# A change to a kernel

A Trainium2 kernel in raw Bass. Each change is traced through the code before it is run; then its result is given, and at the end why.

## The inputs

From the reference program:

~~~python
kernel_name = 'mk_hybrid_d1_jaxref_r8_621e21'
~~~

The reference program's inputs, by name, type and shape:

~~~text
L0_attn_a_q: float32 [4, 1024, 128]
L0_attn_a_w_qs: float32 [128, 1024]
L0_attn_a_w_ks: float32 [128, 1024]
L0_attn_a_w_vs: float32 [128, 1024]
L0_attn_a_w_rel_pos_k: float32 [192, 1024]
L0_attn_a_rel_embed_bias: float32 [1, 8, 1, 128]
L0_attn_a_rel_pos_bias: float32 [1, 8, 1, 128]
L0_attn_a_w_out: float32 [1024, 128]
L0_attn_a_b_out: float32 [128]
L0_attn_b_Wq: float32 [128, 128]
L0_attn_b_bq: float32 [128]
L0_attn_b_Wk: float32 [128, 8]
L0_attn_b_bk: float32 [8]
L0_attn_b_Wv: float32 [128, 8]
L0_attn_b_bv: float32 [8]
L0_attn_b_Wo: float32 [128, 128]
L0_attn_b_bo: float32 [128]
L0_ffn_Wg: float32 [8, 128]
L0_ffn_W1: float32 [8, 512, 128]
L0_ffn_b1: float32 [8, 512]
L0_ffn_Wo: float32 [128, 256]
L0_ffn_bo: float32 [128]
~~~

## The kernel

This version passes the check below. Parts that the changes do not touch are left out, as marked.

~~~python
import math
from contextlib import ExitStack
import numpy as np
import concourse.bass as bass
from concourse import mybir
from concourse.alu_op_type import AluOpType as ALU
F32 = mybir.dt.float32
F32R = mybir.dt.float32r
U32 = mybir.dt.uint32
I32 = mybir.dt.int32
ACT = mybir.ActivationFunctionType
AX = mybir.AxisListType.X
B, L, D = 4, 1024, 128
NT = B * L // 128
H, DK = 8, 128
NF = 96
E, FH = 8, 256
HB, DB = 16, 8
# ... lines 19 to 23 left out
AHEAD = 15
# ... lines 25 to 33 left out
PARTS = ((0, 1), (2,), (3,))
PT = [2 * L // 128 * len(p) + E - 1 for p in PARTS]
PG = [(t + 3) // 4 for t in PT]
PP = [(t + 1) // 2 for t in PT]
MT = PT[0] + 1
SC = float(DK) ** -0.5
SIGNALS = (
    "const b_masked w1_sub tab_cut m_const "
    "d_w d_tab d_tmask    d_late  d_bias d_wo  d_zero d_wb    d_out "
    "ln_t g_mm prod_mm u_mm ga_mm r_mm s_mm t_mm pv_mm out_mm "
    "m_rmm m_tr m_mm m_ftr m_pmm b_pmm b_vmm b_mmm b_nmt b_smm b_pvmm b_ot0 b_ot1 b_at b_omm "
    "ln_sd g_exp wg_hi ws_hi wc_hi tab_hi u_hi ga_hi xn_hi nat_hi "
# ... lines 46 to 52 stand in the diff
    return lambda b, bank: [("ln_stats", p, b), ("ln_total", p, b), ("ln_scale", p, b, 0), ("ln_turn", p, b, 0, bank),
                            ("ln_scale", p, b, 1), ("ln_turn", p, b, 1, bank)]
def gates(g, b):
    return [(u, g, b) for u in ("gt_logits", "gt_best", "gt_place", "gt_share", "gt_combine")]
def ln_rank(p, b):
    return LN_ORDER.index((p, b))
def at(counts, f, part):
    return sum(counts) * f + sum(counts[:part])
def place(f, b):
    part = [b in p for p in PARTS].index(True)
    return [("m_rank", f, b)] + ([("m_slot", f, part)] if b == PARTS[part][-1] else [])
def disp(f, part):
    return [("m_disp", f, n) for b in PARTS[part] for n in range(8 * b, 8 * b + 8)]
def plan_a():
    ln = splits(0)(0, 6)
# ... lines 68 to 87 left out
        for i, it in enumerate(splits(0)(b, 7) + [("x_bias", b)]):
            extra.setdefault(64 * b - 28 + 2 * i, []).append(it)
        for i, it in enumerate(splits(1)(b - 1, 7) + gates(0, b - 1) + place(0, b - 1)):
            extra.setdefault(64 * b + 6 + i, []).append(it)
    for b, part in ((2, 0), (3, 1)):
        for i, it in enumerate(disp(0, part) + [("m_bias", 0, c) for c in PARTS[part]]):
# ... lines 94 to 96 left out
    for s in range(NTI + 6):
# ... lines 98 to 131 left out
            p += [("tlow", pq, jb), ("pv", pq, ja)]
        p += extra.pop(s, [])
# ... lines 134 to 174 stand in the diff
    for i, m in enumerate(rest):
        r.append(m)
        upto = len(few) * (i + 1) // len(rest)
        r += few[at:upto]
        at = upto
    return r
def plan_b():
    def first(b):
        keys = [[("b_keys", b, half, q) for q in range(4)] for half in range(2)]
        return [("b_in", b, 4, 0), ("b_in", b, 4, 1), ("b_in2", b, 4, 0), ("b_in2", b, 4, 1)] + keys[0] + [
            ("b_in", b, 0, 0), ("b_in", b, 0, 1), ("b_in2", b, 0, 0), ("b_in2", b, 0, 1)] + keys[1] + [("b_vals", b)]
    def prepare(n):
        if n > 15:
            return []
        b, g = n // 4, n % 4
        m = [("b_max", b, g, I, q, part) for I in range(7, -1, -1) for q in range(4) for part in range(1 + I // 4)]
        q = [(u, b, g + 1, half) for u in ("b_in", "b_in2") for half in range(2)] if g < 3 else first(b + 1) if b + 1 < B else []
        return spread(m[:32], q) + m[32:]
    def chain(n):
        b, g = n // 4, n % 4
        m = prepare(n + 1)[:AHEAD]
        k = AHEAD // 3
        return m[:k] + [("b_shift", b, g)] + m[k:2 * k] + [("b_shift2", b, g, 0)] + m[2 * k:] + [("b_shift2", b, g, 1)]
# ... lines 198 to 203 left out
    def finish(n):
# ... lines 205 to 207 left out
        for ch in range(2):
            for J in range(4 * ch + 3, -1, -1):
# ... lines 210 to 212 left out
                pw = w
                prev = [("b_pv", b, g, ch, J)]
# ... lines 215 to 221 stand in the diff
               (3, 2): rows[19:22], (3, 3): rows[22:24]}
    for n in range(16):
# ... lines 224 to 231 left out
        for i, it in enumerate(rows_at.get((b, g), [])):
# ... lines 233 to 235 left out
        side = prepare(n + 1)[AHEAD:] + chain(n + 1) if n < 15 else []
# ... lines 237 to 242 left out
        half = len(side) // 2 if g == 1 else len(side)
        side = spread(side[:half], late, 9) + side[half:] if side else late
# ... lines 245 to 263 left out
class Program:
    def __init__(self, nc, dram):
        self.nc, self.dr = nc, dram
        self.ctx = ExitStack()
        with self.ctx as ctx:
            self.S = {n: ctx.enter_context(nc.semaphore(n)) for n in SIGNALS}
            self.d_x = [ctx.enter_context(nc.semaphore(f"d_x{b}")) for b in range(2)]
            self.d_rout = [ctx.enter_context(nc.semaphore(f"d_rout{i}")) for i in range(4)]
            self.d_rin = [ctx.enter_context(nc.semaphore(f"d_rin{i}")) for i in range(NSP)]
            self.d_copy = [ctx.enter_context(nc.semaphore(f"d_copy{i}")) for i in range(2)]
            self.d_spill = [ctx.enter_context(nc.semaphore(f"d_spill{i}")) for i in range(3)]
            self.d_fetch = [ctx.enter_context(nc.semaphore(f"d_fetch{i}")) for i in range(3)]
            self.d_w1 = [ctx.enter_context(nc.semaphore(f"d_w1_{k}")) for k in range(2)]
# ... lines 277 to 282 stand in the diff
            self.plans = plan_a(), plan_f(0, opening) + attention, plan_f(1, [])
            block = ctx.enter_context(nc.Block())
# ... lines 285 to 289 left out
    def memory(self):
        nc = self.nc
        keep = lambda n, s, d=F32: self.ctx.enter_context(nc.sbuf_tensor(n, s, d))
        self.ps = self.ctx.enter_context(nc.psum_tensor("ps", [128, 8, 512], F32))
        self.x = keep("x", [128, NT, 128])
        self.ident = keep("ident", [128, 128])
        self.iota, self.lowmask = keep("iota", [128, E]), keep("lowmask", [128, 2])
        self.xh, self.xl = keep("p_xh", [128, 2 * L], F32R), keep("p_xl", [128, 2 * L], F32R)
        self.xn = keep("p_xn", [128, 4, 128])
        self.st, self.mv = keep("p_st", [128, 8, 6]), keep("p_mv", [128, B + 1, 8, 2])
        self.ve, self.sd, self.rs = keep("p_ve", [128, 8]), keep("p_sd", [128, 8]), keep("p_rs", [128, B + 1, 8])
# ... lines 301 to 307 left out
        self.Wh, self.Wl = keep("w1h", [128, E, 512], F32R), keep("w1l", [128, E, 512], F32R)
# ... lines 309 to 318 left out
        self.sxh, self.sxl = sb("sxh", [128, 2, 512], F32R), sb("sxl", [128, 2, 512], F32R)
        self.xd = sb("xd", [128, 2, 128])
        self.fbo, self.upper, self.ones = sb("fbo", [128, 128]), sb("upper", [128, 128]), sb("ones", [128, 128])
        self.hot, self.both = sb("hot", [128, 2, NT, E]), sb("both", [128, 9, E])
# ... lines 323 to 325 left out
        self.tio, self.mapf, self.mapi = sb("tio", [128, MT]), sb("mapf", [128, MT]), sb("mapi", [128, 3, MT], I32)
        self.slf, self.slot = sb("slf", [128, 2, NT]), sb("slot", [128, 2, NT], U32)
        self.pw = sb("pw", [128, NT, 2])
        self.xsd = [nc.dram_tensor(f"xsd{i}", (PT[i] * 128, 128), F32, kind="Internal").ap() for i in range(3)]
# ... lines 330 to 354 left out
        self.bwh, self.bwl = sb("wh", [128, 6, 128], F32R), sb("wl", [128, 6, 128], F32R)
# ... lines 356 to 365 left out
        self.pst = self.P[:, 0:2, :].rearrange("p a n -> p (a n)")[:, 0:768].rearrange("p (k n) -> p k n", k=6)
        self.os_, self.brl = sb("os", [128, 2, 512]), sb("rl", [128, 2, 4, 4])
# ... lines 368 to 383 stand in the diff
        self.Q.reverse()
    def bottom_row(self, e, out, name, sem, cs):
        v = self.dr[name][:, cs]
        e.dma_start(out[0:127, :], bass.AP(v.tensor, v.offset, [[0, 127], [1, cs.stop - cs.start]])).then_inc(sem, 16)
        e.dma_start(out[127:128, :], v[1:2, :]).then_inc(sem, 16)
    def sync(self, e):
        S, dr = self.S, self.dr
# ... lines 391 to 400 left out
        e.dma_start(self.f0[:, :], bass.AP(dr["feat0"].tensor, 0, [[0, 128], [1, 96]])).then_inc(S["d_bias"], 16)
# ... lines 402 to 407 left out
        e.dma_start(self.bo[:, :], bass.AP(dr["bo_a"].tensor, 0, [[0, 128], [1, 128]])).then_inc(S["d_late"], 16)
        for u in self.plans[0]:
# ... lines 410 to 441 left out
            elif u[0] == "rin":
# ... lines 443 to 448 left out
                src = bass.AP(self.scr.tensor, (t % 4) * 128 * RW + 127, [[RW - 1, 128], [1, L]])
                e.dma_start(self.sp[:, t % NSP, :], src).then_inc(self.d_rin[t % NSP], 16)
        self.first_attention_done(e)
        for plan in self.plans[1:]:
            for u in plan:
                if u[0] == "m_load":
                    self.load_rows(e, u)
# ... lines 456 to 462 stand in the diff
                    e.dma_start(rows, self.gg[f][:, i % 4, 0:k, :]).then_inc(self.d_gs[i % 4], 16)
        xo = dr["out"].rearrange("(n p) d -> p n d", p=128)
        for b in range(B):
            e.wait_ge(S["m_out"], NT + 8 * b + 8)
            e.dma_start(xo[:, 8 * b:8 * b + 8, :], self.x[:, 8 * b:8 * b + 8, :]).then_inc(S["d_out"], 16)
        e.wait_ge(S["d_out"], 16 * B)
    def load_rows(self, e, u):
        S = self.S
# ... lines 471 to 478 stand in the diff
        e.dma_start(self.sx[:, i % 2, 0:k, :], rows).then_inc(self.d_xs[i % 2], 16)
    def first_attention_done(self, e):
        S = self.S
        e.wait_ge(S["x_add"], NQ)
        e.wait_ge(S["g_done"], B - 1)
        e.wait_ge(S["out_mm"], NQ)
        e.wait_ge(S["g_mm"], B - 1)
        e.wait_ge(S["g_exp"], B - 1)
        for t in range(NTI - 4, NTI):
            e.wait_ge(self.d_rout[t % 4], 16 * (t // 4 + 1))
    def gpsimd(self, e):
        S = self.S
        cond = dict(pattern=[[-1, 128]], channel_multiplier=1, base=0)
        e.memset(self.ident[:, :], 0.0).then_inc(S["const"], 1)
# ... lines 493 to 498 left out
        for k, n in enumerate((128, NFB)):
            e.wait_ge(S["tab_hi"], k + 1)
            e.tensor_scalar(self.raw[k], self.raw[k], self.tmask[0:n, 2 * k + 1:2 * k + 2], None, ALU.mult).then_inc(
# ... lines 502 to 504 left out
        for k in range(-1, E):
            if k > 0:
                e.wait_ge(S["w1_lo"], k)
# ... lines 508 to 517 left out
        for i, n0, n in ((0, 0, B * L), (0, B * L, PT[0] * 128 - B * L), (1, 0, PT[1] * 128), (2, 0, PT[2] * 128)):
            e.dma_start(self.xsd[i][n0:n0 + n, :], self.dr["q"][0:n, :]).then_inc(S["d_zero"], 16)
        e.wait_ge(S["w1_lo"], E + 1)
        e.dma_start(self.fbo[:, :], bass.AP(self.dr["bo_f"].tensor, 0, [[0, 128], [1, 128]])).then_inc(S["d_zero"], 16)
# ... lines 522 to 534 left out
        for u in self.plans[1]:
# ... lines 536 to 544 left out
            elif u[0] == "b_load":
# ... lines 546 to 549 left out
                e.dma_start(self.bvo[:, :], bass.AP(dr["bvo_b"].tensor, 0, [[0, 128], [1, 136]])).then_inc(S["d_wb"], 16)
# ... lines 551 to 554 left out
            elif u[0] == "b_zero":
                if u[1]:
                    e.wait_ge(S["m_ftr"], NT)
                    e.wait_ge(S["m_pmm"], NT)
# ... lines 559 to 561 left out
        for u in self.plans[2]:
            self.gpsimd_routed(e, u)
    def gpsimd_routed(self, e, u):
# ... lines 565 to 579 stand in the diff
            if n == 8 * PARTS[part][0]:
                end = at(PP, f, part + 1)
                for p in range(end - 4, end):
                    e.wait_ge(self.d_gs[p % 4], 16 * (p // 4 + 1))
            if i >= 3:
                e.wait_ge(S["m_sum"], i - 2)
            for k in range(2):
                e.indirect_dma_start(self.gb[f][:, i % 3, k, :], None, self.gsd[part],
                                     bass.IndirectOffsetOnAxis(self.slot[:, k, n:n + 1], 0)).then_inc(self.d_gath[i % 3], 16)
    def tensor(self, e):
        self.bank_free = {}
        self.expert = [e.alloc_register(f"expert{i}") for i in range(16)]
# ... lines 592 to 595 left out
    def tensor_side(self, e, u):
        S, ps, free = self.S, self.ps, self.bank_free
        if u[0] == "ln_turn":
            _, p, b, half, bank = u
            n = 2 * ln_rank(p, b) + half + 1
            if n == 1:
                e.wait_ge(S["const"], 2)
# ... lines 603 to 610 stand in the diff
            _, g, b = u
            n = 4 * g + b + 1
            if n == 1:
                e.wait_ge(S["wg_lo"], 1)
            e.wait_ge(S["xn_lo"], 2 * ln_rank(2 * g + 1, b) + 2)
            e.wait_ge(*free[7])
            for k in range(8):
                cs = slice(L * (b % 2) + 128 * k, L * (b % 2) + 128 * k + 128)
                i = mm3(e, ps[:, 7, 8 * k:8 * k + 8], self.xh[:, cs], self.xl[:, cs], self.wgh[:, :], self.wgl[:, :])
            i.then_inc(S["g_mm"], 1)
# ... lines 621 to 626 stand in the diff
            _, f, b = u
            r = B * f + b + 1
            if r == 1:
                e.wait_ge(S["m_const"], 4)
            e.wait_ge(S["m_hot"], r)
# ... lines 632 to 638 left out
        elif u[0] == "m_turn":
            _, f, part, g, bank = u
            i = at(PG, f, part) + g
            e.wait_ge(self.d_xs[i % 2], 16 * (i // 2 + 1))
            e.wait_ge(*free[bank])
            for k in range(min(4, PT[part] - 4 * g)):
                m = e.transpose(ps[:, bank, 128 * k:128 * k + 128], self.sx[:, i % 2, k, :], self.ident[:, :])
# ... lines 646 to 668 stand in the diff
            e.wait_ge(S["m_sum"], i + 1)
            e.wait_ge(*free[bank])
            for k in range(2):
                m = e.transpose(ps[:, bank, 128 * k:128 * k + 128], self.acc[f][:, i % 2, 128 * k:128 * k + 128], self.ident[:, :])
# ... lines 673 to 685 stand in the diff
                e.matmul(yb, self.th[f][:, i % 2, cs], self.ol[:, k, :], start=False, stop=False)
                m = e.matmul(yb, self.tl[f][:, i % 2, cs], self.oh[:, k, :], start=False, stop=k == 1)
            m.then_inc(S["m_pmm"], 1)
            free[bank] = S["m_out"], i + 1
    def tensor_attention_a(self, e):
        S, ps, free = self.S, self.ps, self.bank_free
        xh, xl, ident = self.xh, self.xl, self.ident
        for u in self.plans[0]:
            if u[0] in ("ln_turn", "gt_logits") or u[0][0:2] == "m_":
                self.tensor_side(e, u)
            elif u[0] == "prod":
                _, h, bank = u
                k = lambda w, i: w[:, 128 * i:128 * i + 128]
                wh, wl = self.wsh, self.wsl
# ... lines 700 to 704 left out
                mm3(e, ps[:, bank, 384:512], k(wh, 3), k(wl, 3), k(wh, 4), k(wl, 4)).then_inc(S["prod_mm"], 1)
                free[bank] = S["wc_lo"], h + 1
            elif u[0] in ("u", "g"):
                qd, bank = u[1], u[-1]
                hc, half = qd // 2, qd % 2
                b, slot = hc // H, hc % 3
                cols = slice(L * (b % 2) + 512 * half, L * (b % 2) + 512 * half + 512)
                c0 = 0 if u[0] == "g" else 128 + 128 * u[2]
                wh, wl = self.wc[:, slot, 0, c0:c0 + 128], self.wc[:, slot, 1, c0:c0 + 128]
                if u[0] == "u" and u[2] == 0 and half == 0:
                    if b:
                        e.wait_ge(self.d_fetch[slot], 16 * ((hc - H) // 3 + 1))
                    else:
                        e.wait_ge(S["wc_lo"], hc + 1)
                if u[0] == "u" and u[2] == 0 and hc % H == 0:
                    e.wait_ge(S["xn_lo"], 2 * ln_rank(0, b) + half + 1)
# ... lines 721 to 729 left out
            elif u[0] == "r":
# ... lines 731 to 733 left out
                base, turn, c0 = 896 - 128 * I, 128 * I + 128, 384 * k
# ... lines 735 to 749 left out
            elif u[0] == "s":
# ... lines 751 to 760 left out
                for k in range(2):
                    cs = slice(L * (b % 2) + 512 * k, L * (b % 2) + 512 * k + 512)
# ... lines 763 to 774 left out
            elif u[0] == "pv":
                _, qd, j = u
                slot, b = (8 * qd + j) % 3, qd // 16
# ... lines 778 to 786 left out
                e.matmul(OB, self.natl[:, s, j, :], self.Ph[:, slot, :], start=False, stop=j == 7).then_inc(S["pv_mm"], 1)
            elif u[0] == "out":
                _, qd, bank = u
                slot = qd // 2 % 3
                e.wait_ge(S["o_lo"], qd + 1)
                e.wait_ge(*free[bank])
                for k in range(4):
                    cs = slice(128 * k, 128 * k + 128)
# ... lines 795 to 798 left out
        free[2] = free[3] = S["s_add"], NTI
        free[4] = free[5] = S["p_lo"], 8 * NQ
        free[6] = S["o_lo"], NQ
    def tensor_attention_b(self, e):
        S, ps, free = self.S, self.ps, self.bank_free
        xh, xl, ident = self.xh, self.xl, self.ident
        nin = nmax = nst = nsh = ndiag = 0
        group_masks = {}
        for u in self.plans[1]:
            if u[0] == "b_in":
# ... lines 809 to 814 stand in the diff
                    e.wait_ge(S["xn_lo"], 2 * ln_rank(2, b) + half + 1)
                e.wait_ge(*free[7])
                nin += 1
                mm3(e, ps[:, 7, :], self.bwh[:, g, :], self.bwl[:, g, :], xh[:, cs], xl[:, cs]).then_inc(S["b_pmm"], 1)
                free[7] = S["b_y"], nin
            elif u[0] == "b_vals":
                b = u[1]
                e.wait_ge(*free[7])
                for j in range(8):
                    cs = slice(L * (b % 2) + 128 * j, L * (b % 2) + 128 * j + 128)
# ... lines 825 to 827 left out
            elif u[0] == "b_max":
# ... lines 829 to 831 left out
                if I == 7 and q == 0 and part == 0:
                    e.wait_ge(S["b_y2"], 10 * b + 4 + 2 * g)
# ... lines 834 to 896 left out
            elif u[0] == "b_out2":
                _, b, half = u
                e.wait_ge(*free[7])
                for k in range(4):
                    cs = slice(128 * k, 128 * k + 128)
# ... lines 902 to 911 left out
    def scalar_side(self, e, u):
        S, ps = self.S, self.ps
        if u[0] == "ln_total":
            e.wait_ge(S["ln_var"], ln_rank(u[1], u[2]) + 1)
            e.activation(self.sd[:, :], self.ve[:, :], ACT.Sqrt).then_inc(S["ln_sd"], 1)
        elif u[0] == "ln_turn":
            _, p, b, half, bank = u
            cs = slice(L * (b % 2) + 512 * half, L * (b % 2) + 512 * half + 512)
            e.wait_ge(S["ln_t"], 2 * ln_rank(p, b) + half + 1)
# ... lines 921 to 924 left out
            e.activation(self.xh[:, cs], ps[:, bank, :], ACT.Copy).then_inc(S["xn_hi"], 1)
            if p == 0:
                if b >= 2:
                    e.wait_ge(S["pv_mm"], 128 * (b - 1))
                e.activation(self.nath[:, b % 2, 4 * half:4 * half + 4, :], self.xn[:, :, :], ACT.Copy).then_inc(S["nat_hi"], 1)
# ... lines 930 to 934 left out
        elif u[0] == "m_turn":
            _, f, part, g, bank = u
# ... lines 937 to 951 stand in the diff
            e.wait_ge(self.d_gath[i % 3], 32 * (i // 3 + 1))
            if i >= 2:
                e.wait_ge(S["m_ftr"], i - 1)
            e.activation(self.acc[f][:, i % 2, :], self.gb[f][:, i % 3, 0, :], ACT.Copy,
                         scale=self.pw[:, n, 0:1]).then_inc(S["m_wsum"], 1)
        elif u[0] == "m_fin":
            _, f, n, bank = u
            i = NT * f + n
            e.wait_ge(S["m_ftr"], i + 1)
# ... lines 961 to 970 stand in the diff
            e.wait_ge(S["prod_mm"], h)
        e.wait_ge(S["w_mixed"], h + 1)
        e.activation(self.wsh[:, :], self.wx[:, :], ACT.Copy).then_inc(S["ws_hi"], 1)
    def scalar_attention_a(self, e):
        S, ps = self.S, self.ps
        xin = self.dr["q"].rearrange("(n p) d -> p n d", p=128)
        for u in self.plans[0]:
            if u[0] in ("ln_total", "ln_turn", "gt_place") or u[0][0:2] == "m_":
                self.scalar_side(e, u)
            elif u[0] == "x_load":
                ns = slice(8 * u[1], 8 * u[1] + 8)
                e.dma_start(self.x[:, ns, :], xin[:, ns, :]).then_inc(self.d_x[1], 16)
# ... lines 983 to 985 left out
            elif u[0] == "w1":
                k = u[1]
                if k < E:
                    e.wait_ge(S["w1_sub"], k + 1)
                    e.activation(self.Wh[:, k, :], self.w1st[:, k % 2, :], ACT.Copy).then_inc(S["w1_hi"], 1)
# ... lines 991 to 1006 left out
            elif u[0] == "u":
                _, qd, side, bank = u
                e.wait_ge(S["u_mm"], 2 * qd + side + 1)
                e.activation(self.ua[:, qd % 2, side, :], ps[:, bank, :], ACT.Copy).then_inc(S["u_hi"], 1)
# ... lines 1011 to 1038 left out
                if qd:
                    e.wait_ge(S["out_mm"], qd)
                e.activation(self.osh[:, :], ps[:, 6, :], ACT.Copy).then_inc(S["o_hi"], 1)
# ... lines 1042 to 1048 stand in the diff
                e.activation(self.bwh[:, :, :], self.pst, ACT.Copy).then_inc(S["b_whi"], 1)
                e.wait_ge(S["d_wb"], 64)
                e.activation(self.bvh[:, :], self.wvst[:, :], ACT.Copy).then_inc(S["b_whi"], 1)
            elif u[0] == "b_in":
                g, k = u[2], nin % 2
                e.wait_ge(S["b_pmm"], nin + 1)
                if nin >= 2:
                    e.wait_ge(S["b_y2"], nin - 1)
                e.activation(self.y[:, k, :], ps[:, 7, :], ACT.Identity, bias=self.bq[:, g:g + 1],
                             scale=DB ** -0.5 if g < 4 else 1.0).then_inc(S["b_y"], 1)
# ... lines 1059 to 1061 left out
            elif u[0] == "b_keys":
# ... lines 1063 to 1065 left out
                if q == 0:
                    e.wait_ge(S["b_y2"], 10 * b + half + 1)
# ... lines 1068 to 1072 left out
            elif u[0] == "b_s":
# ... lines 1074 to 1079 left out
                elif nst == 1:
                    e.wait_ge(S["b_wlo"], 1)
# ... lines 1082 to 1100 left out
    def step(self, i):
        i.then_inc(self.S["dve_step"], 1)
        self.steps += 1
    def vector_side(self, e, u):
        S, ps, x = self.S, self.ps, self.x
        if u[0] == "ln_stats":
# ... lines 1107 to 1111 left out
            elif p == 2:
                e.wait_ge(S["m_out"], 8 * b + 8)
# ... lines 1114 to 1118 left out
        elif u[0] == "ln_total":
            mv = self.mv[:, (u[2] + 1) * (u[1] % 2), :, :]
# ... lines 1121 to 1125 left out
            e.tensor_scalar(self.ve[:, :], mv[:, :, 1], EPS_LN, None, ALU.add).then_inc(S["ln_var"], 1)
        elif u[0] == "ln_scale":
            _, p, b, half = u
            n, at_ = ln_rank(p, b), (b + 1) * (p % 2)
            mv, rs = self.mv[:, at_, :, :], self.rs[:, at_, :]
            if half == 0:
                e.wait_ge(S["ln_sd"], n + 1)
                self.step(e.reciprocal(rs, self.sd[:, :]))
                e.wait_ge(S["dve_step"], self.steps)
# ... lines 1135 to 1148 stand in the diff
            cs = slice(L * (b % 2) + 512 * half, L * (b % 2) + 512 * half + 512)
            e.wait_ge(S["xn_hi"], 2 * ln_rank(p, b) + half + 1)
            e.tensor_tensor(self.xl[:, cs], ps[:, bank, :], self.xh[:, cs].bitcast(F32), ALU.subtract).then_inc(S["xn_lo"], 1)
            if p == 0:
                ks = slice(4 * half, 4 * half + 4)
                e.wait_ge(S["nat_hi"], 2 * b + half + 1)
                e.tensor_tensor(self.natl[:, b % 2, ks, :], self.xn[:, :, :], self.nath[:, b % 2, ks, :].bitcast(F32),
# ... lines 1156 to 1192 left out
        elif u[0] == "gt_combine":
            _, g, b = u
            r, ns = 4 * g + b, slice(8 * b, 8 * b + 8)
            e.wait_ge(S["dve_step"], self.steps)
            if r == 0:
                e.wait_ge(S["const"], 3)
                e.wait_ge(S["w1_lo"], E + 1)
# ... lines 1200 to 1203 left out
            if g:
                e.wait_ge(S["m_sum"], NT)
# ... lines 1206 to 1210 left out
            e.tensor_tensor(self.csum[:, ns], self.pv2[:, :, 0], self.pv2[:, :, 1], ALU.add).then_inc(S["g_done"], 1)
            e.wait_ge(S["dve_step"], self.steps)
            e.tensor_tensor(self.both[:, 0:8, :], self.hot[:, 0, ns, :], self.hot[:, 1, ns, :], ALU.add).then_inc(S["m_hot"], 1)
        else:
            self.vector_routed(e, u)
    def vector_routed(self, e, u):
        S, ps, x = self.S, self.ps, self.x
        if u[0] == "m_rank":
            _, f, b = u
            e.wait_ge(S["m_rmm"], B * f + b + 1)
            e.tensor_copy(self.rk[:, b, :], ps[:, 7, 0:72]).then_inc(S["m_rk"], 1)
        elif u[0] == "m_slot":
            _, f, part = u
            tmp, le, bs = self.tmp, self.le, PARTS[part]
            n0, nb, nt = 8 * bs[0], len(bs), 8 * len(bs)
            ns = slice(n0, n0 + nt)
# ... lines 1227 to 1230 left out
            e.wait_ge(S["m_rk"], B * f + bs[-1] + 1)
# ... lines 1232 to 1246 left out
            self.step(e.tensor_tensor(self.base[:, :], self.ends[:, :], self.tiles[:, :], ALU.subtract))
            past = tmp[:, 0:8 * MT].rearrange("p (t e) -> p t e", e=E)
            self.step(e.tensor_tensor(past, over(self.ends[:, :], (0, MT), (1, E)), over(self.tio[:, :], (1, MT), (0, E)), ALU.is_le))
            e.wait_ge(S["dve_step"], self.steps)
            for b in bs:
                r = self.rk[:, b, 0:64].rearrange("p (n e) -> p n e", e=E)
                e.scalar_tensor_tensor(r, over(self.base[:, :], (0, 8), (1, E)), 128.0, r, ALU.mult, ALU.add)
# ... lines 1254 to 1260 stand in the diff
                for b in bs:
                    c0 = 8 * nt * k + 64 * (b - bs[0])
                    i = e.tensor_tensor(tmp[:, c0:c0 + 64].rearrange("p (n e) -> p n e", e=E), self.hot[:, k, 8 * b:8 * b + 8, :],
                                        self.rk[:, b, 0:64].rearrange("p (n e) -> p n e", e=E), ALU.mult)
            self.step(i)
# ... lines 1266 to 1275 stand in the diff
                            ALU.subtract, ALU.mult).then_inc(S["m_xd"], 1)
        elif u[0] == "m_bias":
# ... lines 1278 to 1284 stand in the diff
        elif u[0] == "m_turn":
            _, f, part, g, bank = u
            i, w = at(PG, f, part) + g, 128 * min(4, PT[part] - 4 * g)
            e.wait_ge(S["m_xhi"], i + 1)
# ... lines 1289 to 1301 stand in the diff
            e.wait_ge(S["m_wsum"], i + 1)
            acc = self.acc[f][:, i % 2, :]
            e.scalar_tensor_tensor(acc, self.gb[f][:, i % 3, 1, :], self.pw[:, n, 1:2], acc, ALU.mult, ALU.add).then_inc(S["m_sum"], 1)
        elif u[0] == "m_fin":
            _, f, n, bank = u
            i = NT * f + n
            e.wait_ge(S["m_thi"], i + 1)
# ... lines 1309 to 1318 stand in the diff
        e.wait_ge(S["d_w"], 80 * (h + 1))
        if h:
# ... lines 1321 to 1323 left out
        for k in range(2):
            e.tensor_scalar(wx[:, 128 * k:128 * k + 127], wst[:, 0, 0:127], wst[:, 0, 127:128], SC, ALU.subtract, ALU.mult)
# ... lines 1326 to 1342 left out
    def vector_attention_a(self, e):
        S, ps, x = self.S, self.ps, self.x
        for u in self.plans[0]:
            if u[0][0:3] in ("ln_", "gt_") or u[0][0:2] == "m_":
                self.vector_side(e, u)
            elif u[0] == "x_bias":
# ... lines 1349 to 1352 left out
                e.tensor_tensor(xs, xs, over(self.bo[:, :], (0, 8), (1, 128)), ALU.add).then_inc(S["x_bias"], 1)
# ... lines 1354 to 1358 left out
            elif u[0] == "w1":
                k = u[1]
                if k < E:
                    e.wait_ge(S["w1_hi"], k + 1)
                    e.tensor_tensor(self.Wl[:, k, :], self.w1st[:, k % 2, :], self.Wh[:, k, :].bitcast(F32),
                                    ALU.subtract).then_inc(S["w1_lo"], 1)
                else:
                    e.wait_ge(S["w1_hi"], E + 1)
                    e.tensor_tensor(self.ol[:, :, :].rearrange("p k d -> p (k d)"), self.w1st[:, k % 2, 0:256],
                                    self.oh[:, :, :].rearrange("p k d -> p (k d)").bitcast(F32),
                                    ALU.subtract).then_inc(S["w1_lo"], 1)
# ... lines 1370 to 1382 left out
            elif u[0] == "u":
                _, qd, side, bank = u
# ... lines 1385 to 1436 left out
        S, ps, x = self.S, self.ps, self.x
# ... lines 1438 to 1442 left out
                e.tensor_tensor(self.bwl[:, :, :], self.pst, self.bwh[:, :, :].bitcast(F32), ALU.subtract).then_inc(S["b_wlo"], 1)
                e.wait_ge(S["b_whi"], 2)
                e.tensor_tensor(self.bvl[:, :], self.wvst[:, :], self.bvh[:, :].bitcast(F32), ALU.subtract).then_inc(S["b_wlo"], 1)
                e.wait_ge(S["d_wb"], 64)
                e.tensor_scalar(self.bq[:, 0:4], self.bq[:, 0:4], DB ** -0.5, None, ALU.mult).then_inc(S["b_init"], 1)
# ... lines 1448 to 1557 left out
def features():
# ... lines 1559 to 1569 left out
    ln = (log_gamma(conc) - (conc * np.log(rate)).astype(f)).astype(f)
    pr = (np.exp((lu - ln).astype(f)) + f(1e-8)).astype(f)
    return np.concatenate([fe, fc, pr / pr.max(-1, keepdims=True)], -1).astype(f)
def kernel(**inputs):
# ... lines 1574 to 1584 left out
    def rows(w):
# ... lines 1586 to 1622 left out
~~~

## The check

Each version is built for the chip and then run in the instruction-level simulator with its race detector on. The run must end, and the outputs must be finite and agree with the reference within bounds. A version can fail by a data race, a semaphore race, a deadlock, NaN or inf, wrong values, a read of memory that it has not written, or a refusal by the build. The simulator fills memory that was never written with NaN and refuses most reads of bytes that still belong to an earlier tile.

## Change 1, to the kernel above

~~~diff
--- before.py
+++ after.py
@@ -46,7 +46,7 @@
     "r_act p_exp p_hi o_hi m_xhi m_sig m_wsum m_thi w1_hi  b_whi  b_y b_yh b_keys b_exp b_os b_ahi "
     "dve_step ln_var ln_xn xn_lo nat_lo wg_diff wg_lo w_mixed ws_lo wc_lo tab_lo x_bias "
     "u_lo ga_lo o_lo r_dve s_add p_lo x_add g_lg g_sub g_done "
-    "m_hot m_rk m_map m_xd m_xlo m_gate m_sum m_tlo m_out w1_lo  b_wlo  b_init b_y2 b_vals b_max "
+    "m_hot m_rk m_map m_xd m_slot m_xlo m_gate m_sum m_tlo m_out w1_lo  b_wlo  b_init b_y2 b_vals b_max "
     "b_nm b_q2 b_ao0 b_ao1 b_alo b_out "
 ).split()
 def splits(p):
@@ -134,41 +134,43 @@
     return p + [u for s in sorted(extra) for u in extra[s]]
 def plan_f(f, more):
     groups = [(part, g) for part in range(3) for g in range(PG[part])]
-    side = {0: [("b_load",)] if f == 0 else [("m_bias", 1, 2)]}
-    ln = splits(2 * f + 1)(B - 1, 7)
-    for i, it in zip((1, 2, 3, 5, 6, 8), ln):
-        side.setdefault(i, []).append(it)
-    for i, it in enumerate(gates(f, B - 1) + [None] + place(f, B - 1) + disp(f, 2) + [("m_bias", f, B - 1)]):
-        side.setdefault(10 + i, []).append(it)
+    side = {i: its for i, its in enumerate(
+        [[("ln_stats", 2 * f + 1, B - 1)], [("ln_total", 2 * f + 1, B - 1)], [("ln_scale", 2 * f + 1, B - 1, 0)],
+         [("ln_turn", 2 * f + 1, B - 1, 0, 7), ("ln_scale", 2 * f + 1, B - 1, 1)], [("ln_turn", 2 * f + 1, B - 1, 1, 7)]]
+        + [[u] for u in gates(f, B - 1) + place(f, B - 1)])}
+    side[max(side)] += disp(f, 2)
     if f == 0:
-        side.setdefault(30, []).append(("b_zero", 0))
-        side.setdefault(34, []).append(("b_prepare",))
-    last = [sum(PT[:part + 1]) - 1 for part in range(3)]
+        side[0] = [("b_load",), ("b_zero", 0)] + side[0]
+        side.setdefault(14, []).append(("b_prepare",))
+    else:
+        side.setdefault(14, []).append(("m_bias", 1, 2))
+    last = [sum(PP[:part + 1]) - 1 for part in range(3)]
     for part in range(2):
         side.setdefault(last[part], []).extend(("m_gath", f, n) for b in PARTS[part] for n in range(8 * b, 8 * b + 8))
-    back = [[u for u in (("m_sum", f, n), ("m_fin", f, n - 1, 5 + (n - 1) % 2), ("m_proj", f, n - 2, 7)) if 0 <= u[2] < NT]
-            for n in range(NT + 2)]
-    first, every = last[0] + 9, 2.6
-    p, i, nb = [("m_turn", f, 0, 0, 4), ("m_load", f, 0, 2)], 0, 0
+    def back(n, fin, proj):
+        return [u for u in (("m_sum", f, n), ("m_fin", f, n - 1, fin), ("m_proj", f, n - 2, *proj)) if 0 <= u[2] < NT]
+    first, every = last[0] + 5, 1.1
+    p, j, nb, early = [("m_turn", f, 0, 0, 6), ("m_load", f, 0, 2)], 0, 0, list(more[:6])
     for k, (part, g) in enumerate(groups):
-        for t in range(4 * g, min(4 * g + 4, PT[part])):
-            p.append(("m_mm", f, part, t, i % 4))
-            if t % 2 or t == PT[part] - 1:
-                p.append(("m_store", f, part, t // 2))
-            if t % 4 == 1 and k + 1 < len(groups):
-                p.append(("m_turn", f, *groups[k + 1], 4))
-                if k + 3 < len(groups):
-                    p.append(("m_load", f, *groups[k + 3]))
-            p += [u for u in side.pop(i, []) if u]
-            if i >= first + every * nb:
-                p += back[nb]
+        if k + 1 < len(groups):
+            p.append(("m_turn", f, *groups[k + 1], 6))
+            if k + 3 < len(groups):
+                p.append(("m_load", f, *groups[k + 3]))
+        for n in range(2 * g, min(2 * g + 2, PP[part])):
+            p += [("m_mm", f, part, n, 2 * (j % 3)), ("m_store", f, part, n)]
+            p += side.pop(j, [])
+            if j >= first + every * nb:
+                p += back(nb, 7, ("7p", 256))
                 nb += 1
-            i += 1
+            if nb > 10 and early:
+                p.append(early.pop(0))
+            j += 1
     p += [("m_gath", f, n) for n in range(8 * B - 8, 8 * B)]
-    rest = [u for its in back[nb:] for u in its]
+    rest = [u for n in range(nb, NT + 2) for u in back(n, 4 + n % 2, (3, 0))]
+    rest.insert(len(rest) // 2, ("m_bias", f, B - 1))
     if f == 0:
         rest.append(("b_zero", 1))
-    return p + (spread(more, rest) if more else rest)
+    return p + (spread(early + more[6:], rest) if more else rest)
 def spread(many, few, start=0):
     r, at = list(many[:start]), 0
     rest = many[start:]
@@ -215,7 +217,7 @@
                 if J == 0:
                     prev.append(("b_norm", b, g, ch))
         return r, prev, price
-    opening = splits(2)(0, 7) + first(0) + prepare(0) + chain(0)
+    opening = splits(2)(0, 6) + first(0) + prepare(0) + chain(0)
     out, late, tail = [], [("xb_bias", 0)], []
     rows = disp(1, 0) + disp(1, 1)
     rows_at = {(2, 1): rows[0:4], (2, 2): rows[4:8], (2, 3): rows[8:12], (3, 0): rows[12:16], (3, 1): rows[16:19],
@@ -277,6 +279,7 @@
             self.memory()
             self.d_scat = [ctx.enter_context(nc.semaphore(f"d_scat{i}")) for i in range(2)]
             self.d_xs = [ctx.enter_context(nc.semaphore(f"d_xs{i}")) for i in range(2)]
+            self.d_scat_last = ctx.enter_context(nc.semaphore("d_scat_last"))
             self.d_gs = [ctx.enter_context(nc.semaphore(f"d_gs{i}")) for i in range(4)]
             self.d_gath = [ctx.enter_context(nc.semaphore(f"d_gath{i}")) for i in range(3)]
             opening, attention = plan_b()
@@ -368,16 +371,17 @@
         self.ao = sb("ao", [128, 2, 8, 128])
         self.ah, self.al = sb("ah", [128, 2, 512], F32R), sb("al", [128, 2, 512], F32R)
         self.K, self.Q = [], []
-        self.gg, self.sig, self.gb, self.acc, self.th, self.tl = [], [], [], [], [], []
+        self.gg, self.sig, self.gb, self.acc, self.th, self.tl, self.xn8 = [], [], [], [], [], [], []
         for f in range(2):
             with ExitStack() as c:
                 buf = lambda n, s, d=F32: c.enter_context(nc.sbuf_tensor(f"m_{n}{f}", s, d))
                 self.gg.append(buf("gg", [128, 4, 2, FH]))
-                self.sig.append(buf("sig", [128, 4, FH]))
+                self.sig.append(buf("sig", [128, 3, 2, FH]))
                 self.gb.append(buf("gb", [128, 3, 2, FH]))
                 self.acc.append(buf("acc", [128, 2, FH]))
                 self.th.append(buf("th", [128, 2, FH], F32R))
                 self.tl.append(buf("tl", [128, 2, FH], F32R))
+                self.xn8.append(buf("xn", [128, 8, 128]))
             self.K.append(sb(f"K{1 - f}", [128, 4, L], F32R))
             self.Q.append(sb(f"Q{1 - f}", [128, 4, L], F32R))
         self.K.reverse()
@@ -456,7 +460,7 @@
                 elif u[0] == "m_store":
                     _, f, part, n = u
                     i, k = at(PP, f, part) + n, min(2, PT[part] - 2 * n)
-                    e.wait_ge(S["m_gate"], at(PT, f, part) + 2 * n + k)
+                    e.wait_ge(S["m_gate"], i + 1)
                     if f and part == 0 and n == 0:
                         e.wait_ge(S["m_sum"], NT)
                     rows = self.gsd[part][256 * n:256 * n + 128 * k, :].rearrange("(k p) d -> p k d", p=128)
@@ -471,8 +475,11 @@
         _, f, part, g = u
         i, k = at(PG, f, part) + g, min(4, PT[part] - 4 * g)
         if g == 0:
-            for s in range(2):
-                e.wait_ge(self.d_scat[s], 16 * (NT * f + 8 * PARTS[part][-1] + 8))
+            if part == 2:
+                e.wait_ge(self.d_scat_last, 256 * (f + 1))
+            else:
+                for s in range(2):
+                    e.wait_ge(self.d_scat[s], 16 * (24 * f + 8 * PARTS[part][-1] + 8))
         if i >= 2:
             e.wait_ge(S["m_tr"], i - 1)
         rows = self.xsd[part][512 * g:512 * g + 128 * k, :].rearrange("(k p) d -> p k d", p=128)
@@ -565,15 +572,22 @@
         S = self.S
         if u[0] == "m_disp":
             _, f, n = u
-            i, part = NT * f + n, [n // 8 in p for p in PARTS].index(True)
-            e.wait_ge(S["m_xd"], i + 1)
+            i, part = 24 * f + n, [n // 8 in p for p in PARTS].index(True)
             if i == 0:
                 e.wait_ge(S["d_zero"], 80)
-            if f and n == 8 * PARTS[part][0]:
-                e.wait_ge(S["m_tr"], at(PG, 0, part + 1))
+            if n == 8 * PARTS[part][0]:
+                e.wait_ge(S["m_slot"], 3 * f + part + 1)
+                if f:
+                    e.wait_ge(S["m_tr"], at(PG, 0, part + 1))
+            if part == 2:
+                rows, sem = self.xn8[f][:, n - 24, :], self.d_scat_last
+                e.wait_ge(S["ln_xn"], 2 * ln_rank(2 * f + 1, B - 1) + 2)
+            else:
+                rows, sem = self.xd[:, i % 2, :], self.d_scat[i % 2]
+                e.wait_ge(S["m_xd"], i + 1)
             for k in range(2):
-                e.indirect_dma_start(self.xsd[part], bass.IndirectOffsetOnAxis(self.slot[:, k, n:n + 1], 0),
-                                     self.xd[:, i % 2, :], None).then_inc(self.d_scat[i % 2], 16)
+                e.indirect_dma_start(self.xsd[part], bass.IndirectOffsetOnAxis(self.slot[:, k, n:n + 1], 0), rows,
+                                     None).then_inc(sem, 16)
         elif u[0] == "m_gath":
             _, f, n = u
             i, part = NT * f + n, [n // 8 in p for p in PARTS].index(True)
@@ -603,8 +617,9 @@
             e.wait_ge(S["ln_xn"], n)
             if bank in free:
                 e.wait_ge(*free[bank])
+            xn = self.rows_of(p, b, half)
             for k in range(4):
-                i = e.transpose(ps[:, bank, 128 * k:128 * k + 128], self.xn[:, k, :], self.ident[:, :])
+                i = e.transpose(ps[:, bank, 128 * k:128 * k + 128], xn[:, k, :], self.ident[:, :])
             i.then_inc(S["ln_t"], 1)
             free[bank] = S["xn_lo"], n
         elif u[0] == "gt_logits":
@@ -621,6 +636,8 @@
             free[7] = S["g_lg"], n
         else:
             self.tensor_routed(e, u)
+    def rows_of(self, p, b, half):
+        return self.xn8[p // 2][:, 4 * half:4 * half + 4, :] if p % 2 and b == B - 1 else self.xn[:, :, :]
     def tensor_routed(self, e, u):
         S, ps, free = self.S, self.ps, self.bank_free
         if u[0] == "m_rank":
@@ -646,23 +663,26 @@
             m.then_inc(S["m_tr"], 1)
             free[bank] = S["m_xlo"], i + 1
         elif u[0] == "m_mm":
-            _, f, part, t, bank = u
-            i, s = at(PT, f, part) + t, (at(PG, f, part) + t // 4) % 2
-            if t == 0:
+            _, f, part, n, bank = u
+            i, s = at(PP, f, part) + n, (at(PG, f, part) + n // 2) % 2
+            if n == 0:
                 e.wait_ge(S["m_map"], 3 * f + part + 1)
                 e.wait_ge(S["w1_lo"], E)
-            if t % 8 == 0:
-                n = min(8, PT[part] - t)
-                e.load(self.expert[t % 16:t % 16 + n], self.mapi[0:1, part, t:t + n])
-            if t % 4 == 0:
-                e.wait_ge(S["m_xlo"], at(PG, f, part) + t // 4 + 1)
-            e.wait_ge(*free[bank])
-            k, cs, hb = e.snap(self.expert[t % 16], min_val=0, max_val=E - 1), slice(128 * (t % 4), 128 * (t % 4) + 128), ps[:, bank, :]
-            wh, wl = (w[:, bass.ds(k, 1), :].rearrange("p k n -> p (k n)") for w in (self.Wh, self.Wl))
-            e.matmul(hb, self.sxh[:, s, cs], wh, start=True, stop=False)
-            e.matmul(hb, self.sxh[:, s, cs], wl, start=False, stop=False)
-            e.matmul(hb, self.sxl[:, s, cs], wh, start=False, stop=True).then_inc(S["m_mm"], 1)
-            free[bank] = S["m_gate"], i + 1
+            if n % 4 == 0:
+                t, m = 2 * n, min(8, PT[part] - 2 * n)
+                e.load(self.expert[t % 16:t % 16 + m], self.mapi[0:1, part, t:t + m])
+            if n % 2 == 0:
+                e.wait_ge(S["m_xlo"], at(PG, f, part) + n // 2 + 1)
+            for t in range(2 * n, min(2 * n + 2, PT[part])):
+                hb, cs = ps[:, bank + t % 2, :], slice(128 * (t % 4), 128 * (t % 4) + 128)
+                e.wait_ge(*free[bank + t % 2])
+                k = e.snap(self.expert[t % 16], min_val=0, max_val=E - 1)
+                wh, wl = (w[:, bass.ds(k, 1), :].rearrange("p k n -> p (k n)") for w in (self.Wh, self.Wl))
+                e.matmul(hb, self.sxh[:, s, cs], wh, start=True, stop=False)
+                e.matmul(hb, self.sxh[:, s, cs], wl, start=False, stop=False)
+                m = e.matmul(hb, self.sxl[:, s, cs], wh, start=False, stop=True)
+                free[bank + t % 2] = S["m_gate"], i + 1
+            m.then_inc(S["m_mm"], 1)
         elif u[0] == "m_fin":
             _, f, n, bank = u
             i = NT * f + n
@@ -673,13 +693,13 @@
             m.then_inc(S["m_ftr"], 1)
             free[bank] = S["m_tlo"], i + 1
         elif u[0] == "m_proj":
-            _, f, n, bank = u
+            _, f, n, bank, c0 = u
             i = NT * f + n
             e.wait_ge(S["m_tlo"], i + 1)
             if i == 0:
                 e.wait_ge(S["w1_lo"], E + 1)
-            e.wait_ge(*free[bank])
-            yb = ps[:, bank, 0:128]
+            e.wait_ge(*(free[bank] if bank in free else free[7]))
+            yb = ps[:, 7 if bank == "7p" else bank, c0:c0 + 128]
             for k in range(2):
                 cs = slice(128 * k, 128 * k + 128)
                 e.matmul(yb, self.th[f][:, i % 2, cs], self.oh[:, k, :], start=k == 0, stop=False)
@@ -809,6 +829,7 @@
                 _, b, g, half = u
                 cs = slice(L * (b % 2) + 512 * half, L * (b % 2) + 512 * half + 512)
                 if nin == 0:
+                    e.wait_ge(*free["7p"])
                     e.wait_ge(S["b_wlo"], 2)
                     e.wait_ge(S["b_init"], 4)
                 if g == 4:
@@ -937,15 +958,17 @@
             i, w = at(PG, f, part) + g, 128 * min(4, PT[part] - 4 * g)
             e.wait_ge(S["m_tr"], i + 1)
             if i >= 2:
-                e.wait_ge(S["m_mm"], self.tiles_until(i - 2))
+                e.wait_ge(S["m_mm"], self.pairs_until(i - 2))
             e.activation(self.sxh[:, i % 2, 0:w], ps[:, bank, 0:w], ACT.Copy).then_inc(S["m_xhi"], 1)
         elif u[0] == "m_mm":
-            _, f, part, t, bank = u
-            i = at(PT, f, part) + t
+            _, f, part, n, bank = u
+            i, k = at(PP, f, part) + n, min(2, PT[part] - 2 * n)
+            if i == 0:
+                self.first_attention_done(e)
             e.wait_ge(S["m_mm"], i + 1)
-            if i >= 4:
-                e.wait_ge(S["m_gate"], i - 3)
-            e.activation(self.sig[f][:, i % 4, :], ps[:, bank, FH:512], ACT.Tanh, scale=0.5).then_inc(S["m_sig"], 1)
+            if i >= 3:
+                e.wait_ge(S["m_gate"], i - 2)
+            e.activation(self.sig[f][:, i % 3, 0:k, :], ps[:, bank:bank + k, FH:512], ACT.Tanh, scale=0.5).then_inc(S["m_sig"], 1)
         elif u[0] == "m_sum":
             _, f, n = u
             i = NT * f + n
@@ -961,10 +984,10 @@
             if i >= 2:
                 e.wait_ge(S["m_pmm"], i - 1)
             e.activation(self.th[f][:, i % 2, :], ps[:, bank, 0:FH], ACT.Copy).then_inc(S["m_thi"], 1)
-    def tiles_until(self, group):
+    def pairs_until(self, group):
         f, g = divmod(group, sum(PG))
         part = [g < sum(PG[:p + 1]) for p in range(3)].index(True)
-        return at(PT, f, part) + min(4 * (g - sum(PG[:part])) + 4, PT[part])
+        return at(PP, f, part) + min(2 * (g - sum(PG[:part])) + 2, PP[part])
     def scalar_weights(self, e, h):
         S = self.S
         if h:
@@ -1042,7 +1065,6 @@
     def scalar_attention_b(self, e):
         S, ps = self.S, self.ps
         nin = nst = 0
-        self.first_attention_done(e)
         for u in self.plans[1]:
             if u[0] == "b_prepare":
                 e.wait_ge(S["d_wb"], 64)
@@ -1135,14 +1157,15 @@
             if 2 * n + half:
                 e.wait_ge(S["ln_t"], 2 * n + half)
                 e.wait_ge(S["nat_lo"], 2 * sum(ln_rank(0, i) < n for i in range(B)) + (half if p == 0 else 0))
+            xn = self.rows_of(p, b, half)
             for k in range(4):
                 m = 4 * half + k
-                i = e.tensor_scalar(self.xn[:, k, :], x[:, 8 * b + m, :], mv[:, m, 0:1], rs[:, m:m + 1],
+                i = e.tensor_scalar(xn[:, k, :], x[:, 8 * b + m, :], mv[:, m, 0:1], rs[:, m:m + 1],
                                     ALU.subtract, ALU.mult)
             if p != 2:
                 self.step(i)
                 e.wait_ge(S["dve_step"], self.steps)
-                i = e.memset(self.xn[:, :, 127:128], 1.0)
+                i = e.memset(xn[:, :, 127:128], 1.0)
             i.then_inc(S["ln_xn"], 1)
         elif u[0] == "ln_turn":
             _, p, b, half, bank = u
@@ -1254,7 +1277,7 @@
             self.step(e.reduce_sum(self.mapf[:, :], past, axis=AX))
             e.wait_ge(S["dve_step"], self.steps)
             if f:
-                e.wait_ge(S["m_mm"], at(PT, f, 0))
+                e.wait_ge(S["m_mm"], at(PP, f, 0))
                 e.wait_ge(S["m_sum"], NT * f)
             e.tensor_scalar(self.mapi[:, part, :], self.mapf[:, :], float(E - 1), None, ALU.min).then_inc(S["m_map"], 1)
             for k in range(2):
@@ -1266,10 +1289,12 @@
             e.wait_ge(S["dve_step"], self.steps)
             self.step(e.reduce_sum(self.slf[:, :, ns], tmp[:, 0:16 * nt].rearrange("p (k n e) -> p k n e", k=2, e=E), axis=AX))
             e.wait_ge(S["dve_step"], self.steps)
-            self.step(e.tensor_copy(self.slot[:, :, ns], self.slf[:, :, ns]))
+            e.tensor_copy(self.slot[:, :, ns], self.slf[:, :, ns]).then_inc(S["m_slot"], 1)
         elif u[0] == "m_disp":
             _, f, n = u
-            i, b = NT * f + n, n // 8
+            i, b = 24 * f + n, n // 8
+            if b == B - 1:
+                return
             if i >= 2:
                 e.wait_ge(self.d_scat[i % 2], 32 * (i // 2))
             e.tensor_scalar(self.xd[:, i % 2, 0:127], x[:, n, 0:127], self.mv[:, 1 + b, n % 8, 0:1], self.rs[:, 1 + b, n % 8:n % 8 + 1],
@@ -1278,7 +1303,10 @@
             _, f, b = u
             if f == 0 and b == 0:
                 e.wait_ge(S["d_zero"], 80)
-            e.wait_ge(S["m_xd"], NT * f + 8 * b + 8)
+            if b < B - 1:
+                e.wait_ge(S["m_xd"], 24 * f + 8 * b + 8)
+            else:
+                e.wait_ge(S["ln_xn"], 2 * ln_rank(2 * f + 1, b) + 2)
             for n in range(8 * b, 8 * b + 8):
                 i = e.scalar_tensor_tensor(x[:, n, :], self.fbo[:, :], self.csum[:, n:n + 1], x[:, n, :], ALU.mult, ALU.add)
             self.step(i)
@@ -1289,13 +1317,13 @@
             e.tensor_tensor(self.sxl[:, i % 2, 0:w], ps[:, bank, 0:w], self.sxh[:, i % 2, 0:w].bitcast(F32),
                             ALU.subtract).then_inc(S["m_xlo"], 1)
         elif u[0] == "m_mm":
-            _, f, part, t, bank = u
-            i, p = at(PT, f, part) + t, at(PP, f, part) + t // 2
+            _, f, part, n, bank = u
+            i, k = at(PP, f, part) + n, min(2, PT[part] - 2 * n)
             e.wait_ge(S["m_sig"], i + 1)
-            if t % 2 == 0 and p >= 4:
-                e.wait_ge(self.d_gs[p % 4], 16 * (p // 4))
-            e.scalar_tensor_tensor(self.gg[f][:, p % 4, t % 2, :], self.sig[f][:, i % 4, :], 1.0, ps[:, bank, 0:FH], ALU.add,
-                                   ALU.mult).then_inc(S["m_gate"], 1)
+            if i >= 4:
+                e.wait_ge(self.d_gs[i % 4], 16 * (i // 4))
+            e.scalar_tensor_tensor(self.gg[f][:, i % 4, 0:k, :], self.sig[f][:, i % 3, 0:k, :], 1.0, ps[:, bank:bank + k, 0:FH],
+                                   ALU.add, ALU.mult).then_inc(S["m_gate"], 1)
         elif u[0] == "m_sum":
             _, f, n = u
             i = NT * f + n
@@ -1309,10 +1337,10 @@
             e.tensor_tensor(self.tl[f][:, i % 2, :], ps[:, bank, 0:FH], self.th[f][:, i % 2, :].bitcast(F32),
                             ALU.subtract).then_inc(S["m_tlo"], 1)
         elif u[0] == "m_proj":
-            _, f, n, bank = u
+            _, f, n, bank, c0 = u
             e.wait_ge(S["dve_step"], self.steps)
             e.wait_ge(S["m_pmm"], NT * f + n + 1)
-            e.tensor_tensor(x[:, n, :], ps[:, bank, 0:128], x[:, n, :], ALU.add).then_inc(S["m_out"], 1)
+            e.tensor_tensor(x[:, n, :], ps[:, 7 if bank == "7p" else bank, c0:c0 + 128], x[:, n, :], ALU.add).then_inc(S["m_out"], 1)
     def vector_weights(self, e, h):
         S = self.S
         wst, gst, wx, z = self.wst, self.gst, self.wx, self.wx[:, 640:896].rearrange("p (a f) -> p a f", a=2)
~~~

### Trace

1. Hunks in order.
- SIGNALS gains `m_slot`.
- `plan_f` walks pairs of tiles. Turns go to bank 6 and pairs to banks 0/1, 2/3, 4/5. `m_fin` uses bank 7 and `m_proj` uses "7p" at column 256; later they use 4/5 and bank 3. Six LN items come early.
- `opening` turns on bank 6. `d_scat_last` is new.
- `sig` becomes [128,3,2,256] and `xn8` is added, inside memory later reused by K/Q.
- `m_store` and `load_rows` counts change. `m_disp` indexes by 24f+n and part 2 scatters from `xn8`.
- `rows_of`, paired `m_mm`, `m_proj` with c0, and a wait in `b_in` appear.
- Scalar: `pairs_until`, wider Tanh, `first_attention_done` moved to the first `m_mm`.
- Vector: `xn` view, `m_slot` increment, `m_disp` return for b=3, `m_bias` waits, paired gate, `m_proj` view.

2. Sizes: PT = 39, 23, 23; PG = 10, 6, 6 (22 in all); PP = 20, 12, 12 (44 in all). The m_ buffers per partition are gg 8192, sig 6144, gb 6144, acc, th and tl 2048 each, xn 4096, together 30720 bytes. K plus Q of one index is 2·4·1024·4 = 32768, so the overlay does not raise the peak.

3. Does `xn8[0]` get overwritten while in use? m_…0 lies under K1/Q1. `b_zero` 1 waits `m_ftr` ≥ 32 and `m_pmm` ≥ 32. The last `m_ftr` follows gathers, stores, matmuls and the part-2 load, which waited `d_scat_last` ≥ 256. The scatter has therefore read `xn8[0]`. For f=1 the region is K0/Q0, last belonging to b=2 while the attention ends with b=3.

4. Is `xn8[0]` or `sig` written before the first attention is over? Scalar calls `self.first_attention_done(e)` before its first Tanh. Vector's j=0 gate waits `m_sig` ≥ 1, and `ln_scale` (1,3,0) is in side[2], after it. Before that point only the turn copies to `sxh`/`sxl` run. They are declared with the same `sb` and beside `xd` and `hot`, which plan_a already uses; the binding of `sb` is left out.

5. Side schedule: indices 0–4 hold LN, 5–9 gates, 10 `m_rank`, 11 `m_slot` plus eight `m_disp`. Group 16 (part 2, g=0) is loaded at k=13, j=26, after j=11. Gathers stand at j=19 and j=31, after the stores of their part. No engine meets an item whose data producer is later in the plan here; the gathers' waits on `m_sum` are left to step 13.

6. Turn chain: `m_load` k+3 needs `m_tr` ≥ k+2, given by turn k+1, which precedes it. Scalar turn i=k+1 waits `pairs_until(k-1)`. For i=11, group 9 gives min(20,20) = 20; for i=12, group 10 gives 20+2 = 22. Both lie earlier. Slots `(at(PG)+n//2)%2` match i%2.

7. Pairs: j=0 uses banks 0,1; j=20 banks 4,5; j=43 bank 2 only, since tile 22 is alone and k=1. `free[bank+t%2]` takes `m_gate` i+1. `sig` slot i%3 waits `m_gate` ≥ i-2, which releases pair i-3. `gg` slot i%4 waits `d_gs` ≥ 16·(i//4): i=20 needs 80, exactly stores 0,4,…,16. f=1 starts at 44, divisible by 4. A read over two banks is allowed; advanced details of the Trainium skill say one instruction may read several PSUM banks.

8. Register load: n=16 gives t=32 and m=min(8,7)=7, into registers 0–6. Nothing is snapped unloaded.

9. Scatter counts: i = 24f+n. Each parity receives 32 per two rows, so part 0 ends at 256 and `16*(0+16)` is 256; part 1 gives 384. At f=1, i=24 waits 32·12 = 384. Row 16 can be scattered only after vector saw 256, so a later increment cannot meet the earlier wait. `d_scat_last` gets 16·16 = 256 per f; f=1 scatters wait `m_tr` ≥ 22, hence after the wait for 256. Full totals are what the DMA page of the Trainium skill requires.

10. `m_slot` rises once per part, and its waits 3f+part+1 follow that order. Overwriting `slot` at f=1 is behind `m_sum` ≥ 32. The b=3 rows are normalized with column 127 set to 1.0, and `ln_xn` at rank·2+2 covers both halves.

11. Back schedule: first=24, step 1.1. Trips emit nb=0 at j=24, none at 25, nb=1 at 26, nb=10 at 35, none at 36, nb=17 at 43. So 18 are emitted and projections reach n=15. `rest` has 14·3+2+1 = 45 items and `m_bias` enters at index 22, between `m_sum` 25 and `m_fin` 24, after `m_proj` 22. Does it meet unordered writes of x[24:32]? No: `m_proj` 24 comes later and waits `dve_step`.

12. Early LN: nb is 11 at j=35, so projections 0–8 precede `ln_stats` (2,0), which waits `m_out` ≥ 8. Its six items fill j=35–40, and bank 6 passes through `free[6]` between turns and LN. LN rank (1,3) precedes (2,0).

13. Gathers: `m_gath` 15 waits `m_sum` ≥ 13, supplied by `back(12)` at j=38. No gpsimd item that this sum needs comes later; the queue drains.

14. Bank 7: `m_fin` writes columns 0:256 under `free[7]`; `m_proj` writes 256:384 under `free["7p"]`. Bytes do not overlap, and no accumulation group is interleaved with a transpose. In f=1 the key holds the stale `m_out` 16. Can attention's data in 256:384 still be read? No: `m_fin` 0 and 1 of f=1 already waited on `free[7]` on the same queue. `b_in` waits `free["7p"]` before taking the whole bank.

15. Step 14 leaves one exposure. PE may write `m_proj` 1 while scalar reads `m_fin` 2 in bank 7, same quadrants. The PSUM page of the Trainium skill calls this PSUM_COLLISION on silicon, even for disjoint columns. The byte ranges are all ordered. Whether the simulator's detector works by bank is not shown by the printed code.

16. Rest: fin on 4/5 and proj on 3 go through `free`. The attention-b users of those banks (lines 834–896) are left out. PP, `m_bias` (1,2) and output waits agree in f=1.

17. Weighing: the counts, slots and byte hazards traced all close. The riskiest new access is `m_proj` in the upper columns of bank 7, closed for bytes by `free["7p"]` and the added `b_in` wait. The bank-level overlap of step 15 is the main threat, and would be met first as B if the detector counts it. The forecast is a pass, with limited confidence.

Verdict before the run: it passes the check (chance of passing: 60 in 100).

### Result

The version failed with a data race.

~~~text
PsumBankConflict: PSUM bank conflict (core 0): PE WRITE(ps) and the earlier DVE READ(ps) both use PSUM bank 7, partitions 0-31, and nothing orders them: the earlier instruction is DVE instruction #2540 and engine PE is only synchronized with DVE instructions through #2539.
Prior Instruction I-35951 : DVE TensorTensor wait:S[m_pmm]>=1 out=[dt.float32@x_set:[[4096, 128], [1, 128]]] in=[dt.float32@ps_set+3840:[[4096, 128], [1, 128]], dt.float32@x_set:[[4096, 128], [1, 128]]] op=AluOpType.add  update:S[m_out]++1
Current Instruction I-14768 :  PE Matmult wait:S[m_tlo]>=2 out=[dt.float32@ps_set+3584:[[4096, 128], [1, 128]]] in=[dt.float32@ident_set:[[128, 128], [1, 128]], dt.float32@m_acc0_set:[[512, 128], [1, 128]]] start_tensor_calc=True stop_tensor_calc=True is_transpose=True tile_size=(128, 128) tile_position=(0, 0) 
~~~

## Trying a fix

Step 15 found this bank-level exposure. In the message, PE's transpose for `m_fin` 2 (`m_tlo` ≥ 2, offset 3584) meets DVE's `m_proj` 0 read (`m_pmm` ≥ 1, offset 3840). Separate keys 7 and "7p" leave both directions unordered; one key must serialize bank 7.

~~~diff
--- before.py
+++ after.py
@@ -161,5 +161,5 @@
             p += side.pop(j, [])
             if j >= first + every * nb:
-                p += back(nb, 7, ("7p", 256))
+                p += back(nb, 7, (7, 256))
                 nb += 1
             if nb > 10 and early:
@@ -830,5 +830,4 @@
                 cs = slice(L * (b % 2) + 512 * half, L * (b % 2) + 512 * half + 512)
                 if nin == 0:
-                    e.wait_ge(*free["7p"])
                     e.wait_ge(S["b_wlo"], 2)
                     e.wait_ge(S["b_init"], 4)
~~~

With one key, `m_fin` 2 waits `m_out` ≥ 1, and `m_proj` 1 waits `m_tlo` ≥ 3, so bank 7 has one owner at a time. Every such wait names an earlier plan item, so no cycle arises. `b_in` already waits `free[7]`, which ends on `m_out` 16, and its "7p" wait must go. The left-out attention users of banks 3, 4 and 5 remain the main risk. Chance of passing: 77 in 100.

The patched version passed the check.

The pass confirms that one key orders bank 7 for the simulator's detector; the patched version was not run on a chip. It cures the fault. The upper columns stay, but the patch gives up letting a projection be written while `m_fin` of the same trip is still read, and letting an `m_fin` be written while the projection of the trip before is still read; within one bank neither overlap is allowed. The `"7p"` branches in both `m_proj` handlers are now dead and can be tidied away.

## Why change 1 failed

The deciding rule is in the message and in the Trainium skill's PSUM page: two engines may not use one bank and quadrant at once, disjoint columns included. On a chip, an overlap in time raises PSUM_COLLISION and can corrupt the read. Whether this schedule overlaps in time on a chip was not tested.

Before the change, `m_fin` had banks 5 and 6 and `m_proj` had bank 7, each under its own `free[bank]`.

The trace in hindsight. Step 14 went wrong. It closed bank 7 with "Bytes do not overlap" and took `free[7]` and `free["7p"]` as sufficient, though each guards only its own columns. Step 15 then cited the right rule but left it open as unshown whether the detector works by bank. The printed check does not say so, but the PSUM page settles the chip, and the missing order can be read from the printed waits, so step 17 was wrong to forecast a pass.

Step 15's pair, PE's `m_proj` 1 against the scalar read of `m_fin` 2, is not the one reported. It is a second unordered pair by the printed waits: `m_proj` 1 needs only `m_tlo` ≥ 2 and `m_out` ≥ 1. The patched version orders it too, since `m_proj` 1 now waits `m_tlo` ≥ 3.

Listing DVE's order `m_sum` 2, `m_fin` 1, `m_proj` 0 beside the waits of `m_fin` 2 would have shown the reported pair. The plan arithmetic of steps 11 to 13 recounts correctly.

To carry over. When a change packs two kinds of result into different columns of one PSUM bank with separate release semaphores, check that any two accesses by different engines to the same bank and quadrant, reads and writes alike, are ordered, not just those to the same bytes.
